# A change to a kernel

A Trainium2 kernel in Tile for eight cores. Each change is traced through the code before it is run; then its result is given, and at the end why.

## The inputs

From the reference program:

~~~python
kernel_name = 'mk_flamingo_gated_d1_seqx_r8_808dc8'
~~~

The reference program's inputs, by name, type and shape, before any split over the cores:

~~~text
x: bfloat16 [2, 512, 128]
ctx_1024: bfloat16 [2, 32, 128]
g_xattn: bfloat16 [1]
g_ffn: bfloat16 [1]
L0_xattn_Wq: bfloat16 [128, 128]
L0_xattn_bq: bfloat16 [128]
L0_xattn_Wk: bfloat16 [128, 128]
L0_xattn_bk: bfloat16 [128]
L0_xattn_Wv: bfloat16 [128, 128]
L0_xattn_bv: bfloat16 [128]
L0_xattn_Wo: bfloat16 [128, 128]
L0_ffn_Wg: bfloat16 [8, 128]
L0_ffn_W1: bfloat16 [8, 128, 512]
L0_ffn_b1: bfloat16 [8, 512]
L0_ffn_W2: bfloat16 [8, 512, 128]
L0_ffn_b2: bfloat16 [8, 128]
~~~

## The kernel

This version passes the check below.

~~~python
import numpy as np
import ml_dtypes
from concourse import mybir
import concourse.bass as bass
BF = mybir.dt.bfloat16
F32 = mybir.dt.float32
U32 = mybir.dt.uint32
ACT = mybir.ActivationFunctionType
ALU = mybir.AluOpType
AX = mybir.AxisListType
ENG = mybir.EngineType
def input_shard_spec():
    return {
        "x": (("core_a",), ("core_b", "hbm"), None),
        "ctx_1024": (("core_a",), None, None),
    }
def kernel(tc, ins, outs):
    with tc.sbuf_pool(name="sb", bufs=1) as sb, tc.psum_pool(name="ps", bufs=1) as ps:
        body(tc, ins, outs, sb, ps)
def body(tc, ins, outs, sb, ps):
    nc = tc.nc
    out = outs[0]
    x, ctx = ins["x"], ins["ctx_1024"]
    Wq, Wk, Wv, Wo = (ins["L0_xattn_" + n] for n in ("Wq", "Wk", "Wv", "Wo"))
    bq, bk, bv = (ins["L0_xattn_" + n] for n in ("bq", "bk", "bv"))
    Wg, W1, b1, W2, b2 = (ins["L0_ffn_" + n] for n in ("Wg", "W1", "b1", "W2", "b2"))
    V, A, P, T, SY = nc.vector, nc.scalar, nc.gpsimd, nc.tensor, nc.sync
    every = sb.tile([128, 1024], BF, name="every")
    with tc.manual_schedule(engines={ENG.PE, ENG.Activation, ENG.DVE, ENG.Pool, ENG.SP}):
        def S(shape, dt, name):
            return sb.tile(shape, dt, name=name)
        def bank(n, dt, name):
            return ps.tile([128, 512 if dt == F32 else 1024], dt, name=name, offset=2048 * n)
        def mm(o, l, r, start, stop):
            return T.matmul(o, l, r, start=start, stop=stop, skip_group_check=True)
        x_sb = S([128, 128], BF, "x_sb")
        ctx_sb = S([128, 128], BF, "ctx_sb")
        wk_sb, wq_sb, wv_sb, wo_sb = (S([128, 128], BF, n) for n in ("wk_sb", "wq_sb", "wv_sb", "wo_sb"))
        bkc, bqc, bvc = (S([128, 1], BF, n) for n in ("bkc", "bqc", "bvc"))
        gc = S([128, 2], BF, "gc")
        BR = S([128, 512], BF, "BR")
        wg_sb = S([128, 128], BF, "wg_sb")
        b2s = S([128, 128], BF, "b2s")
        w1_sb = S([128, 8, 512], BF, "w1_sb")
        w2_sb = S([128, 8, 4, 128], BF, "w2_sb")
        dummy = S([128, 512], BF, "dummy")
        ident = S([128, 128], BF, "ident")
        mask16 = S([128, 16], BF, "mask16")
        em = S([128, 4, 16], BF, "em")
        Gx = S([128, 128], BF, "Gx")
        eps, one = S([128, 1], F32, "eps"), S([128, 1], F32, "one")
        A.preload_act_table_set("natural_log_exp_and_others")
        V.memset(dummy[:], 0.0)
        V.memset(ident[:], 0.0)
        V.memset(mask16[:], 1.0)
        V.memset(em[:], 1.0)
        V.memset(eps[:], 1e-5)
        V.memset(one[:], 1.0)
        V.memset(ctx_sb[32:64, :], 0.0)
        V.memset(ctx_sb[64:128, :], 0.0)
        V.memset(BR[:], 0.0)
        V.memset(wg_sb[:], 0.0)
        V.memset(b2s[:], 0.0)
        V.memset(Gx[:], 0.0)
        SY.dma_start(out=x_sb[:], in_=x[0])
        SY.dma_start(out=wk_sb[:], in_=Wk[:, :])
        SY.dma_start(out=ctx_sb[0:32, :], in_=ctx[0])
        SY.dma_start(out=wq_sb[:], in_=Wq[:, :])
        SY.dma_start(out=bkc[:], in_=bk[:].unsqueeze(1))
        SY.dma_start(out=bqc[:], in_=bq[:].unsqueeze(1))
        SY.dma_start(out=gc[:, 0:1], in_=ins["g_xattn"][:].unsqueeze(0).to_broadcast([128, 1]))
        SY.dma_start(out=wv_sb[:], in_=Wv[:, :])
        SY.dma_start(out=gc[:, 1:2], in_=ins["g_ffn"][:].unsqueeze(0).to_broadcast([128, 1]))
        SY.dma_start(out=wo_sb[:], in_=Wo[:, :])
        SY.dma_start(out=wg_sb[0:8, :], in_=Wg[:, :])
        SY.dma_start(out=bvc[:], in_=bv[:].unsqueeze(1))
        SY.dma_start(out=BR[0:8, :], in_=b1[:, :])
        for e in range(0, 8, 2):
            SY.dma_start(out=w1_sb[:, e:e + 2, :], in_=W1[e:e + 2].rearrange("e h i -> h e i"))
        SY.dma_start(out=b2s[0:8, :], in_=b2[:, :])
        for e in range(0, 8, 2):
            SY.dma_start(out=w2_sb[:, e:e + 2], in_=W2[e:e + 2].rearrange("e (p c) h -> p e c h", c=4))
        P.affine_select(out=ident[:], in_=ident[:], compare_op=ALU.not_equal, fill=1.0, base=0,
                        pattern=[[-1, 128]], channel_multiplier=1)
        P.affine_select(out=mask16[:], in_=mask16[:], compare_op=ALU.is_ge, fill=0.0, base=0,
                        pattern=[[-8, 16]], channel_multiplier=1)
        P.affine_select(out=mask16[:], in_=mask16[:], compare_op=ALU.is_ge, fill=0.0, base=7,
                        pattern=[[8, 16]], channel_multiplier=-1)
        kmask = S([128, 16, 32], BF, "kmask")
        P.tensor_copy(kmask[:], mask16[:].unsqueeze(2).to_broadcast([128, 16, 32]))
        P.affine_select(out=em[:], in_=em[:], compare_op=ALU.is_ge, fill=0.0, base=0,
                        pattern=[[128, 4], [-32, 16]], channel_multiplier=1)
        P.affine_select(out=em[:], in_=em[:], compare_op=ALU.is_ge, fill=0.0, base=31,
                        pattern=[[-128, 4], [32, 16]], channel_multiplier=-1)
        ef = S([128, 4, 16, 8], BF, "ef")
        for j in range(4):
            P.tensor_copy(ef[:, j], em[:, j].unsqueeze(2).to_broadcast([128, 16, 8]))
        tg = S([128, 2], F32, "tg")
        P.tensor_scalar(tg[:], gc[:], 30.0, None, op0=ALU.min)
        cent = S([128, 128], BF, "cent")
        V.tensor_scalar(cent[:], ident[:], -1.0 / 128, None, op0=ALU.add)
        iota = S([128, 8], F32, "iota")
        P.iota(iota[:], pattern=[[1, 8]], base=0, channel_multiplier=0, allow_small_or_imprecise_dtypes=True)
        wb = bank(7, F32, "wb")
        def warm(k, n=512):
            for _ in range(k):
                mm(wb[:, 0:n], dummy[:, 0:128], dummy[:, 0:n], True, True)
        def sel(r, n):
            return ident[:, r:r + 1].to_broadcast([128, n])
        b1v = BR[:].rearrange("e (p c) -> e p c", c=4)
        hp = {}
        hbank = (5, 6, 7, 2, 3, 0, 4, 1)
        def prefill(e):
            hp[e] = bank(hbank[e], F32, "hp%d" % e)
            for c in range(4):
                mm(hp[e][:, 128 * c:128 * c + 128], b1v[:, :, c], sel(e, 128), c == 0, False)
        warm(4)
        warm(2, 128)
        st1 = S([128, 6], F32, "st1")
        V.bn_stats(st1[:], x_sb[:])
        mv1 = S([128, 2], F32, "mv1")
        V.bn_aggr(mv1[:], st1[:])
        ln1 = S([128, 1], F32, "ln1")
        r1 = S([128, 1], BF, "r1")
        bkf = S([128, 1], F32, "bkf")
        xc = S([128, 128], BF, "xc")
        V.tensor_scalar(xc[:], x_sb[:], mv1[:, 0:1], None, op0=ALU.subtract)
        t0 = bank(0, BF, "t0")
        T.transpose(t0[:, 0:128], wk_sb[:], ident[:])
        warm(1, 128)
        t1 = bank(3, BF, "t1")
        T.transpose(t1[:, 0:128], ctx_sb[:], ident[:])
        wkT = S([128, 128], BF, "wkT")
        A.activation(ln1[:], mv1[:, 1:2], ACT.Ln, bias=eps[:])
        A.copy(wkT[:], t0[:, 0:128])
        A.activation(r1[:], ln1[:], ACT.Exp, scale=-0.5)
        t3 = bank(1, BF, "t3")
        T.transpose(t3[:, 0:128], xc[:], ident[:])
        warm(2, 128)
        t2 = bank(2, BF, "t2")
        T.transpose(t2[:, 0:128], wq_sb[:], ident[:])
        ctxT = S([128, 4, 32], BF, "ctxT")
        V.tensor_copy(ctxT[:], t1[:, 0:32].unsqueeze(1).to_broadcast([128, 4, 32]))
        V.tensor_copy(bkf[:], bkc[:])
        wqT = S([128, 128], BF, "wqT")
        V.tensor_copy(wqT[:], t2[:, 0:128])
        xcT = S([128, 128], BF, "xcT")
        A.copy(xcT[:], t3[:, 0:128])
        kt = bank(0, F32, "kt")
        mm(kt[:, 0:32], wkT[:], ctxT[:, 0], True, True)
        rb = bank(4, F32, "rb")
        mm(rb[:, 0:128], r1[:].to_broadcast([128, 128]), ident[:], True, True)
        warm(3, 128)
        rbs = S([128, 128], F32, "rbs")
        A.copy(rbs[:], rb[:, 0:128])
        ktb = S([128, 32], BF, "ktb")
        V.tensor_scalar(ktb[:], kt[:, 0:32], bkf[:], None, op0=ALU.add)
        q0 = bank(1, F32, "q0")
        mm(q0[:, 0:128], wqT[:], xcT[:], True, True)
        xtp = bank(7, BF, "xtp")
        T.transpose(xtp[:, 0:128], x_sb[:], ident[:])
        t5 = bank(5, BF, "t5")
        T.transpose(t5[:, 0:128], wv_sb[:], ident[:])
        wvT = S([128, 128], BF, "wvT")
        A.copy(wvT[:], t5[:, 0:128])
        KB = S([128, 16, 32], BF, "KB")
        KBf = KB[:].rearrange("p h m -> p (h m)")
        def mask_k(i):
            V.tensor_tensor(KB[:, 8 * i:8 * i + 8], ktb[:].unsqueeze(1).to_broadcast([128, 8, 32]),
                            kmask[:, 8 * i:8 * i + 8], op=ALU.mult)
        mask_k(0)
        qT = S([128, 128], BF, "qT")
        V.tensor_tensor(qT[:], q0[:, 0:128], rbs[:], op=ALU.mult)
        mask_k(1)
        sA, sB = bank(2, F32, "sA"), bank(3, F32, "sB")
        sTA, sTB = bank(0, F32, "sTA"), bank(4, F32, "sTB")
        bqb = bqc[:].to_broadcast([128, 128])
        A.activation(tg[:], tg[:], ACT.Exp, scale=2.0)
        A.activation(tg[:], tg[:], ACT.Ln, bias=one[:])
        A.activation(tg[:], tg[:], ACT.Exp, scale=-1.0)
        P.tensor_scalar(tg[:], tg[:], -2.0, 1.0, op0=ALU.mult, op1=ALU.add)
        hg = S([128, 1], F32, "hg")
        P.tensor_scalar(hg[:], tg[:, 1:2], 0.5, None, op0=ALU.mult)
        nm = S([128, 16], BF, "nm")
        pT = S([128, 512], BF, "pT")
        v4 = bank(6, F32, "v4")
        v4b = S([128, 128], BF, "v4b")
        for i, s in enumerate((sA, sB)):
            mm(s[:, 0:256], bqb, KBf[:, 256 * i:256 * i + 256], True, False)
            mm(s[:, 0:256], qT[:], KBf[:, 256 * i:256 * i + 256], False, True)
            V.tensor_reduce(nm[:, 8 * i:8 * i + 8], s[:, 0:256].rearrange("p (h m) -> p h m", h=8), AX.X, ALU.max,
                            negate=True)
        mm(v4[:, 0:128], ctxT[:].rearrange("p j m -> p (j m)"), wvT[:], True, True)
        A.copy(v4b[:], v4[:, 0:128])
        VB = S([128, 4, 128], BF, "VB")
        V.tensor_tensor(VB[:], v4b[:].unsqueeze(1).to_broadcast([128, 4, 128]),
                        ef[:].rearrange("p j h d -> p j (h d)"), op=ALU.mult)
        for i, s in enumerate((sTA, sTB)):
            for j in range(2):
                k = 256 * i + 128 * j
                mm(s[:, 128 * j:128 * j + 128], KBf[:, k:k + 128], bqb, j == 0, False)
                mm(s[:, 128 * j:128 * j + 128], KBf[:, k:k + 128], qT[:], False, False)
            for h in range(8):
                p = 32 * (h % 4)
                T.matmul(s[p:p + 32, 128 * (h // 4):128 * (h // 4) + 128],
                         nm[:, 8 * i + h:8 * i + h + 1].to_broadcast([128, 32]), ident[:], start=False, stop=True,
                         tile_position=(0, p), skip_group_check=True)
            A.activation(pT[:, 256 * i:256 * i + 256], s[:, 0:256], ACT.Exp, scale=8 ** -0.5)
        T.transpose(xtp[:, 128:256], wg_sb[:], ident[:])
        xT = S([128, 128], BF, "xT")
        A.copy(xT[:], xtp[:, 0:128])
        wgT = S([128, 8], BF, "wgT")
        V.tensor_copy(wgT[:], xtp[:, 128:136])
        wop = bank(5, F32, "wop")
        cw = S([128, 8], BF, "cw")
        mm(wop[:, 0:128], wo_sb[:], cent[:], True, False)
        mm(wop[:, 128:256], wo_sb[:], ident[:], False, False)
        mm(v4[:, 256:264], cent[:], wgT[:], False, True)
        V.tensor_copy(cw[:], v4[:, 256:264])
        x2c, x2r = bank(0, F32, "x2c"), bank(1, F32, "x2r")
        V.memset(x2c[:, 128:129], (128 * 1e-5) ** 0.5)
        woT = S([128, 264], BF, "woT")
        V.tensor_scalar(woT[:, 0:256], wop[:, 0:256], tg[:, 0:1], None, op0=ALU.mult)
        smp, otp = bank(2, F32, "smp"), bank(3, F32, "otp")
        for i in range(2):
            for j in (2 * i, 2 * i + 1):
                mm(smp[:, 0:128], ef[:, j].rearrange("p h d -> p (h d)"), pT[:, 128 * j:128 * j + 128], j == 0, j == 3)
            for j in (2 * i, 2 * i + 1):
                mm(otp[:, 0:128], VB[:, j], pT[:, 128 * j:128 * j + 128], j == 0, j == 3)
        lsm = S([128, 128], F32, "lsm")
        A.activation(lsm[:], smp[:, 0:128], ACT.Ln)
        rsm = S([128, 128], F32, "rsm")
        A.activation(rsm[:], lsm[:], ACT.Exp, scale=-1.0)
        mm(v4[:, 264:272], wo_sb[:], cw[:], False, True)
        V.tensor_scalar(woT[:, 256:264], v4[:, 264:272], tg[:, 0:1], None, op0=ALU.mult)
        bvb = bvc[:].to_broadcast([128, 128])
        x2t = x2r[:, 256:384]
        mm(x2c[:, 0:128], xT[:], cent[:], True, False)
        mm(x2r[:, 0:128], xT[:], ident[:], True, False)
        mm(x2r[:, 128:136], xT[:], cw[:], False, False)
        mm(x2t, cent[:], xT[:], False, False)
        mm(x2c[:, 0:128], bvb, woT[:, 0:128], False, False)
        mm(x2t, woT[:, 0:128], bvb, False, False)
        prefill(6)
        mm(x2r[:, 0:136], bvb, woT[:, 128:264], False, False)
        prefill(1)
        oT = S([128, 128], BF, "oT")
        V.tensor_tensor(oT[:], otp[:, 0:128], rsm[:], op=ALU.mult)
        mm(x2c[:, 0:128], oT[:], woT[:, 0:128], False, True)
        mm(x2r[:, 0:136], oT[:], woT[:, 128:264], False, False)
        mm(x2t, woT[:, 0:128], oT[:], False, True)
        sq = S([128, 129], F32, "sq")
        ss = S([128, 1], F32, "ss")
        A.activation(sq[:], x2c[:, 0:129], ACT.Square, accum_out=ss[:])
        lg = S([128, 8], F32, "lg")
        V.tensor_copy(lg[:], x2r[:, 128:136])
        x2ts = S([128, 128], F32, "x2ts")
        V.tensor_copy(x2ts[:], x2t)
        top = S([128, 8], F32, "top")
        V.max(top[:], lg[:])
        x2s = S([128, 128], F32, "x2s")
        V.tensor_copy(x2s[:], x2r[:, 0:128])
        ln2 = S([128, 1], F32, "ln2")
        r2 = S([128, 1], BF, "r2")
        A.activation(ln2[:], ss[:], ACT.Ln, scale=1.0 / 128)
        A.activation(r2[:], ln2[:], ACT.Exp, scale=-0.5)
        r2f = S([128, 1], F32, "r2f")
        A.activation(r2f[:], ln2[:], ACT.Exp, scale=-0.5)
        A.preload_act_table_set("gelu_and_others")
        prefill(2)
        prefill(0)
        mm(x2r[:, 384:512], r2[:].to_broadcast([128, 128]), ident[:], False, True)
        prefill(3)
        prefill(4)
        prefill(5)
        idx = S([128, 8], U32, "idx")
        V.max_index(idx[:], top[:], lg[:])
        idf = S([128, 2], F32, "idf")
        V.tensor_copy(idf[:], idx[:, 0:2])
        xmT = S([128, 128], BF, "xmT")
        V.tensor_tensor(xmT[:], x2r[:, 384:512], x2ts[:], op=ALU.mult)
        dl, dr = S([128, 1], F32, "dl"), S([128, 1], F32, "dr")
        V.tensor_scalar(dl[:], top[:, 0:1], top[:, 1:2], -0.5, op0=ALU.subtract, op1=ALU.mult)
        V.tensor_scalar(dr[:], dl[:], r2f[:], None, op0=ALU.mult)
        m1, md, ms, G0, G = (S([128, 8], F32, n) for n in ("m1", "md", "ms", "G0", "G"))
        V.tensor_scalar(m1[:], iota[:], idf[:, 0:1], None, op0=ALU.is_equal)
        V.scalar_tensor_tensor(md[:], iota[:], idf[:, 1:2], m1[:], op0=ALU.is_equal, op1=ALU.subtract)
        V.scalar_tensor_tensor(ms[:], iota[:], idf[:, 1:2], m1[:], op0=ALU.is_equal, op1=ALU.add)
        th = S([128, 1], F32, "th")
        A.activation(th[:], dr[:], ACT.Tanh)
        V.scalar_tensor_tensor(G0[:], md[:], th[:], ms[:], op0=ALU.mult, op1=ALU.add)
        V.tensor_scalar(Gx[:, 0:8], G0[:], hg[:], None, op0=ALU.mult)
        V.tensor_scalar(G[:], G0[:], hg[:], None, op0=ALU.mult)
        xmp = bank(1, BF, "xmp")
        hT = {}
        def up(e):
            w1v = w1_sb[:, e, :].rearrange("k (p c) -> k p c", c=4)
            for c in range(4):
                mm(hp[e][:, 128 * c:128 * c + 128], w1v[:, :, c], xmT[:], False, c == 3)
            hT[e] = S([128, 512], BF, "hT%d" % e)
            A.activation(hT[e][:], hp[e][:], ACT.Gelu)
        acc = [x2s, None]
        mine = S([128, 128], BF, "mine")
        def down(e):
            o = ob[e][:, 0:128]
            for c in range(4):
                mm(o, hT[e][:, 128 * c:128 * c + 128], w2_sb[:, e, c], c == 0, c == 3)
        def gate(e):
            i = 1 if e in (5, 7) else 0
            na = S([128, 128], F32, "acc%d" % e)
            o, g = ob[e][:, 0:128], G[:, e:e + 1]
            if e == 5:
                V.tensor_scalar(na[:], o, g, None, op0=ALU.mult)
            else:
                V.scalar_tensor_tensor(na[:], o, g, acc[i][:], op0=ALU.mult, op1=ALU.add)
            acc[i] = na
            if e == 7:
                V.tensor_tensor(mine[:], acc[0][:], acc[1][:], op=ALU.add)
        ob = {}
        def exp(e):
            ob[e] = bank(hbank[e if e < 7 else 0], F32, "o%d" % e)
            down(e)
            gate(e)
        up(0)
        up(1)
        up(2)
        up(3)
        T.transpose(xmp[:, 128:256], Gx[:], ident[:])
        GT = S([128, 128], BF, "GT")
        V.tensor_copy(GT[:], xmp[:, 128:256])
        exp(0)
        up(4)
        ob[1] = bank(hbank[1], F32, "o1")
        down(1)
        mm(ob[1][:, 128:256], GT[:], b2s[:], False, True)
        gate(1)
        accb = S([128, 128], F32, "accb")
        V.tensor_tensor(accb[:], ob[1][:, 128:256], acc[0][:], op=ALU.add)
        acc[0] = accb
        up(5)
        exp(2)
        up(6)
        prefill(7)
        exp(3)
        up(7)
        for e in range(4, 8):
            exp(e)
    with tc.collective(replica_groups=[list(range(8))], shared_outs=[every[:]], sems=1) as cc:
        (recv,) = cc.sems
        n = cc.remote_dma_broadcast_einops(every[:], mine[:], remote_sem=recv,
                                           repeat="R (a b) f -> S (R a) (b f)", sizes={"b": 8})
        cc.wait_inc(recv, n, acquire=[every[:]])
    of = out[:, :, :].flatten().rearrange("(p f) -> p f", p=128)
    nc.sync.dma_start(out=of, in_=every[:])
~~~

## The check

Each version is built for the chip and then run in the instruction-level simulator with its race detector on. The run must end, and the outputs must be finite and agree with the reference within bounds. A version can fail by a data race, a semaphore race, a deadlock, NaN or inf, wrong values, a read of memory that it has not written, or a refusal by the build. The simulator fills memory that was never written with NaN and refuses most reads of bytes that still belong to an earlier tile. Tile gives a tile its slot at its first write; tiles of one tag take their slots in the order in which the code first writes them, while other ready work may be reordered; a deadlock over slots is found when the kernel is built.

## Change 1, to the kernel above

~~~diff
--- before.py
+++ after.py
@@ -122,7 +122,6 @@
         V.bn_aggr(mv1[:], st1[:])
         ln1 = S([128, 1], F32, "ln1")
         r1 = S([128, 1], BF, "r1")
-        bkf = S([128, 1], F32, "bkf")
         xc = S([128, 128], BF, "xc")
         V.tensor_scalar(xc[:], x_sb[:], mv1[:, 0:1], None, op0=ALU.subtract)
         t0 = bank(0, BF, "t0")
@@ -141,7 +140,6 @@
         T.transpose(t2[:, 0:128], wq_sb[:], ident[:])
         ctxT = S([128, 4, 32], BF, "ctxT")
         V.tensor_copy(ctxT[:], t1[:, 0:32].unsqueeze(1).to_broadcast([128, 4, 32]))
-        V.tensor_copy(bkf[:], bkc[:])
         wqT = S([128, 128], BF, "wqT")
         V.tensor_copy(wqT[:], t2[:, 0:128])
         xcT = S([128, 128], BF, "xcT")
@@ -151,18 +149,15 @@
         rb = bank(4, F32, "rb")
         mm(rb[:, 0:128], r1[:].to_broadcast([128, 128]), ident[:], True, True)
         warm(3, 128)
+        ktb = S([128, 32], BF, "ktb")
+        A.activation(ktb[:], kt[:, 0:32], ACT.Identity, bias=bkc[:])
         rbs = S([128, 128], F32, "rbs")
         A.copy(rbs[:], rb[:, 0:128])
-        ktb = S([128, 32], BF, "ktb")
-        V.tensor_scalar(ktb[:], kt[:, 0:32], bkf[:], None, op0=ALU.add)
         q0 = bank(1, F32, "q0")
         mm(q0[:, 0:128], wqT[:], xcT[:], True, True)
         xtp = bank(7, BF, "xtp")
         T.transpose(xtp[:, 0:128], x_sb[:], ident[:])
-        t5 = bank(5, BF, "t5")
-        T.transpose(t5[:, 0:128], wv_sb[:], ident[:])
-        wvT = S([128, 128], BF, "wvT")
-        A.copy(wvT[:], t5[:, 0:128])
+        warm(3, 128)
         KB = S([128, 16, 32], BF, "KB")
         KBf = KB[:].rearrange("p h m -> p (h m)")
         def mask_k(i):
@@ -175,12 +170,6 @@
         sA, sB = bank(2, F32, "sA"), bank(3, F32, "sB")
         sTA, sTB = bank(0, F32, "sTA"), bank(4, F32, "sTB")
         bqb = bqc[:].to_broadcast([128, 128])
-        A.activation(tg[:], tg[:], ACT.Exp, scale=2.0)
-        A.activation(tg[:], tg[:], ACT.Ln, bias=one[:])
-        A.activation(tg[:], tg[:], ACT.Exp, scale=-1.0)
-        P.tensor_scalar(tg[:], tg[:], -2.0, 1.0, op0=ALU.mult, op1=ALU.add)
-        hg = S([128, 1], F32, "hg")
-        P.tensor_scalar(hg[:], tg[:, 1:2], 0.5, None, op0=ALU.mult)
         nm = S([128, 16], BF, "nm")
         pT = S([128, 512], BF, "pT")
         v4 = bank(6, F32, "v4")
@@ -190,22 +179,34 @@
             mm(s[:, 0:256], qT[:], KBf[:, 256 * i:256 * i + 256], False, True)
             V.tensor_reduce(nm[:, 8 * i:8 * i + 8], s[:, 0:256].rearrange("p (h m) -> p h m", h=8), AX.X, ALU.max,
                             negate=True)
-        mm(v4[:, 0:128], ctxT[:].rearrange("p j m -> p (j m)"), wvT[:], True, True)
-        A.copy(v4b[:], v4[:, 0:128])
+        t5 = bank(5, BF, "t5")
+        wvT = S([128, 128], BF, "wvT")
         VB = S([128, 4, 128], BF, "VB")
-        V.tensor_tensor(VB[:], v4b[:].unsqueeze(1).to_broadcast([128, 4, 128]),
-                        ef[:].rearrange("p j h d -> p j (h d)"), op=ALU.mult)
         for i, s in enumerate((sTA, sTB)):
             for j in range(2):
                 k = 256 * i + 128 * j
                 mm(s[:, 128 * j:128 * j + 128], KBf[:, k:k + 128], bqb, j == 0, False)
                 mm(s[:, 128 * j:128 * j + 128], KBf[:, k:k + 128], qT[:], False, False)
+            if i == 0:
+                T.transpose(t5[:, 0:128], wv_sb[:], ident[:])
+                A.copy(wvT[:], t5[:, 0:128])
+                A.activation(tg[:], tg[:], ACT.Exp, scale=2.0)
+                A.activation(tg[:], tg[:], ACT.Ln, bias=one[:])
             for h in range(8):
                 p = 32 * (h % 4)
                 T.matmul(s[p:p + 32, 128 * (h // 4):128 * (h // 4) + 128],
                          nm[:, 8 * i + h:8 * i + h + 1].to_broadcast([128, 32]), ident[:], start=False, stop=True,
                          tile_position=(0, p), skip_group_check=True)
+            if i == 0:
+                mm(v4[:, 0:128], ctxT[:].rearrange("p j m -> p (j m)"), wvT[:], True, True)
+                A.copy(v4b[:], v4[:, 0:128])
+                V.tensor_tensor(VB[:], v4b[:].unsqueeze(1).to_broadcast([128, 4, 128]),
+                                ef[:].rearrange("p j h d -> p j (h d)"), op=ALU.mult)
             A.activation(pT[:, 256 * i:256 * i + 256], s[:, 0:256], ACT.Exp, scale=8 ** -0.5)
+        A.activation(tg[:], tg[:], ACT.Exp, scale=-1.0)
+        P.tensor_scalar(tg[:], tg[:], -2.0, 1.0, op0=ALU.mult, op1=ALU.add)
+        hg = S([128, 1], F32, "hg")
+        P.tensor_scalar(hg[:], tg[:, 1:2], 0.5, None, op0=ALU.mult)
         T.transpose(xtp[:, 128:256], wg_sb[:], ident[:])
         xT = S([128, 128], BF, "xT")
         A.copy(xT[:], xtp[:, 0:128])
~~~

### Trace

1. The diff, hunk by hunk.
 - Hunk 1 removes the tile `bkf` ([128, 1] F32, SBUF).
 - Hunk 2 removes `V.tensor_copy(bkf[:], bkc[:])`.
 - Hunk 3 makes `ktb` with `A.activation(ktb[:], kt[:, 0:32], ACT.Identity, bias=bkc[:])`, ahead of the `rbs` copy (banks 0 and 4). It removes the `t5`/`wvT` lines and puts `warm(3, 128)` after the transpose into `xtp` (bank 7).
 - Hunk 4 removes three `tg` activations and the two Pool operations that make `tg` and `hg`.
 - Hunk 5 moves `t5` (bank 5), `wvT`, the `v4` matmul (bank 6), `v4b`, `VB` and the first two `tg` activations into the `i == 0` trip of the score loop. The rest of the `tg`/`hg` chain goes after the loop.

2. Removal of `bkf`. Its only reader was `V.tensor_scalar(ktb[:], kt[:, 0:32], bkf[:], None, op0=ALU.add)`, which is also removed. No name is left dangling.

3. The new `ktb`. Is the operand form legal, and are its bytes written first? `kt[:, 0:32]` is written by the matmul into bank 0 a few lines earlier, and `bkc` by its DMA at the top. The output is SBUF, so the 4-byte rule for PSUM writes does not apply. The Trainium skill's page on activation tables says bias may be a per-partition pointer and that bf16 and fp32 operands work whichever table is read; it does not state a bias dtype separately. Identity is filler of the kind that sits in every set. The value is still K plus its bias, rounded to bf16. A builder limit on a bf16 bias is not shown in the printed lines, so a small doubt remains.

4. Order on the scalar queue around it: `xcT` copy, `ktb`, `rbs` copy. `ktb` needs `kt`, which needs `wkT` and `ctxT`, both made before, and `bkc`, loaded by its DMA at the top. `rbs` needs `rb`, from `r1`, already made. `mask_k(0)` on the vector engine waits for `ktb`. No wait here points backwards.

5. The added `warm(3, 128)`. The function is `mm(wb[:, 0:n], dummy[:, 0:128], dummy[:, 0:n], True, True)` and `wb = bank(7, F32, "wb")`. `bank` uses `offset=2048 * n`, so `wb` covers bytes 14336 to 16383 of each PSUM partition. With n = 128 in F32 each warm matmul writes bytes 14336 to 14847.
 The lines directly before are `xtp = bank(7, BF, "xtp")` and `T.transpose(xtp[:, 0:128], x_sb[:], ident[:])`. `xtp` has the same offset, and its columns 0 to 127 in BF take bytes 14336 to 14591. The two tiles overlap completely, and the three new writes cover every byte the transpose wrote.

6. Who used `wb` before? `warm(4)`, `warm(2, 128)`, `warm(1, 128)`, `warm(2, 128)` and `warm(3, 128)` after `rb` all precede `xtp`'s first write. In the version before the change the last access of `wb` is that last one, so `wb` can be released and `xtp` takes bank 7. After the change the last accesses of `wb` are three matmuls that follow `xtp`'s first write.

7. Does `xtp` die before the new warm? No. `T.transpose(xtp[:, 128:256], wg_sb[:], ident[:])` follows the score loop, and `A.copy(xT[:], xtp[:, 0:128])` and `V.tensor_copy(wgT[:], xtp[:, 128:136])` read after that. So `xtp` is live from before the warm until after it, while `wb` is live on both sides of `xtp`'s first write.

8. What happens to slots? A tile gets its slot at its first write, and a tile's release depends on all its accessors. `xtp`'s first write needs bank 7 free, thus the release of `wb`. That release needs the three added matmuls. PE is among the engines in `tc.manual_schedule(engines={ENG.PE, ...})`, so its instructions keep the written order: the transpose into `xtp` stands before those matmuls. The transpose waits for the release, the release waits for the matmuls, and the matmuls stand behind the transpose. That is a cycle on one queue, with no other engine able to break it.

9. Could the overlap be harmless if no slot wait arose? `dummy` is all zeros from `V.memset(dummy[:], 0.0)`, and each matmul has start true, so it overwrites. The skill's PSUM page says PE writes land in issue order. `xT` would then read zeros where x transposed stood, and `x2c`, `x2r` and `x2t` would lose the residual x. So the line is fatal either way; only the form differs.

10. Bank 5, with `t5` moved. Other users of bank 5 are `wop` (after the loop), `hp[0]` and later outputs. `t5` is read by `A.copy(wvT[:], t5[:, 0:128])` in trip 0, before `wop`'s first write. Closed.

11. Score loop, trip 0. `s = sTA` in bank 0, after `kt` was read by `ktb`. PE runs four score matmuls, the `t5` transpose, eight `nm` matmuls on h = 0..7 at p = 0, 32, 64, 96 twice, then the `v4` matmul. The scalar queue runs the `wvT` copy, `tg` Exp, `tg` Ln, the `v4b` copy, then `pT[:, 0:256]`. The `v4` matmul needs `wvT`, whose copy needs `t5`, all earlier. `pT` needs the `nm` matmuls, and `v4b` needs `v4`, which is earlier on PE. No cycle.

12. Trip 1 adds nothing beyond the old code: `sTB` in bank 4, `rb` already read by `rbs`. `v4` in bank 6 still starts with its start-true matmul before `mm(v4[:, 256:264], ..., False, True)`, so the later columns still find cleared bits.

13. The `tg` chain: min on Pool at the top, Exp, Ln in trip 0, Exp and the Pool affine after the loop, then `hg`. First reader of the result is `woT` through `tg[:, 0:1]`, later in the text; `hg` is first read at `Gx`. Exp and Ln remain before the switch to the gelu set. `VB` is written in trip 0 and first read in the `otp` loop. Closed.

14. Weighing. Step 8 is certain on every schedule, because it lies within one ordered queue, and it is met at build time, ahead of any value. The second reading is the overwrite of step 9, giving wrong values if explicit offsets carried no release wait. A refused read of `xtp` is third, and a refusal of the bf16 bias a small fourth. The forecast is a slot deadlock between `wb` and `xtp` in bank 7.

Verdict before the run: it deadlocks (chance of passing: 3 in 100).

### Result

The version deadlocked.

~~~text
concourse.bass_interp.DeadlockException: Deadlock detected!
Tile xtp_229 (needed by I-230, InstMatmult from kernel.py::159) is waiting for a slot of tag 'offset=14336 bytes=2048 bufs=1 align_bytes=32' of pool 'ps' (bufs=1); all of that tag's slots are held by wb_180.
If the tiles on a line above must be live at the same time, raise bufs= for their tag or give some of them another tag.
If tiles on the same bytes must be live at the same time, give one of them other bytes, for example with offset= or a larger ring window.
Core 0, ins I-231, InstMatmult from kernel.py::35 deadlocked waiting for instruction I-230, InstMatmult from kernel.py::159 to start in instruction I-231
Core 0, ins I-232, InstMatmult from kernel.py::35 deadlocked waiting for instruction I-231, InstMatmult from kernel.py::35 to start in instruction I-232
Core 0, ins I-233, InstMatmult from kernel.py::35 deadlocked waiting for instruction I-232, InstMatmult from kernel.py::35 to start in instruction I-233
Core 0, ins I-249, InstTensorReduce from kernel.py::180 deadlocked waiting for instruction I-248, InstMatmult from kernel.py::35 to complete in instruction I-249
Core 0, ins I-252, InstTensorReduce from kernel.py::180 deadlocked waiting for instruction I-251, InstMatmult from kernel.py::35 to complete in instruction I-252
Core 0, ins I-252, InstTensorReduce from kernel.py::180 deadlocked waiting for instruction I-249, InstTensorReduce from concourse/kernels
~~~

## Trying a fix

Step 8 found it: `xtp_229`, first written by I-230 (line 159), needs the slot at offset 14336 held by `wb_180`. I-231 to I-233 from line 35 are the added `warm(3, 128)`; they must precede that first write.

~~~diff
--- before.py
+++ after.py
@@ -156,7 +156,7 @@
         q0 = bank(1, F32, "q0")
         mm(q0[:, 0:128], wqT[:], xcT[:], True, True)
+        warm(3, 128)
         xtp = bank(7, BF, "xtp")
         T.transpose(xtp[:, 0:128], x_sb[:], ident[:])
-        warm(3, 128)
         KB = S([128, 16, 32], BF, "KB")
         KBf = KB[:].rearrange("p h m -> p (h m)")
~~~

All uses of `wb` now precede the first write of `xtp` on the PE queue, so bank 7 is released before it is needed and nothing later overwrites x transposed. No tile or byte is added. The moved `t5`, `v4` and `tg` lines keep their producers ahead. The bf16 bias got past instruction construction, since later instructions are numbered; its run in the simulator, and its rounding, remain the small risk. Chance of passing: 93 in 100.

The patched version passed the check.

The run confirms that `wb` releases bank 7 in time; it does not prove the moved hunks singly, and the patched version was not run on a chip. The patch cures the fault for the check, keeps all three warm matmuls and gives up only their place behind the transpose. "must precede" holds only while they write `wb`: a tile in bank 5 or 6, unused until `t5` or `v4`, offers another place. "nothing later overwrites" is too wide: `prefill(2)` writes bank 7, after `xT` is copied.

## Why change 1 failed

The rule comes from the check's text, which gives a tile its slot at its first write, and from the message, which shows a single slot for the tag. With one slot, a tile's last use must not stand behind the next tile's first write on the same queue where `tc.manual_schedule` keeps that queue in the written order. Before the change every `warm` call stood above `xtp`, which protected these lines.

On a chip. The build stops while the instructions are being ordered, so no program exists and nothing reaches a chip.

The trace in hindsight. The forecast of a deadlock was right; steps 5 to 8 decided it and hold.

The second outcome in step 9, overwriting of the transposed x, was never reached. The patched version does not have it, because the warm matmuls now come before the transpose.

Step 3 left a doubt whether a bf16 `bias=bkc[:]` is accepted. The patched version keeps that line and passes, so the check accepts it. In the same pass the moved `t5`, `v4` and `tg` work of steps 10 to 13 met no fault, though no run tested any of it alone.

To carry over. When a change adds a use of a tile whose slot is the only one of its tag, as at a fixed PSUM offset, directly or through a helper, compare that tile's new last access with the first write of the next tile in that slot; on one queue that `tc.manual_schedule` keeps in the written order the last access must come first.
